# A change to a kernel

A Trainium2 kernel in raw Bass. Each change is traced through the code before it is run; then its result is given, and at the end why.

## The inputs

From the reference program:

~~~python
kernel_name = 'mk_gnn_resnorm_d1_gnn_r8_dc64ba'
_drawn_inputs = setup_inputs
def setup_inputs(seed: int=0):
    np.random.seed(seed)
    _w = jnp.asarray
    def _rec_inputs():
        import jax
        import jax.numpy as jnp
        _gk = jax.random.key(seed)
        x = -0.001812 + 1 * jax.random.normal(jax.random.fold_in(_gk, 1), (12500, 32), jnp.float32)
        _s = jax.random.randint(jax.random.fold_in(_gk, 2), (200000,), 0, 12500, jnp.int32)
        _d = jax.random.randint(jax.random.fold_in(_gk, 3), (200000,), 0, 12500, jnp.int32)
        _loop = jnp.arange(12500, dtype=jnp.int32)
        src = jnp.concatenate([_s, _d, _loop])
        dst = jnp.concatenate([_d, _s, _loop])
        _o = jnp.argsort(dst, stable=True)
        src = src[_o]
        dst = dst[_o]
        edge_attr_10 = jax.random.uniform(jax.random.fold_in(_gk, 12), (412500, 10), jnp.float32, 0.0, 0.999998)
        edge_attr_3 = 0.00158508 + 0.999651 * jax.random.normal(jax.random.fold_in(_gk, 13), (412500, 3), jnp.float32)
        edge_weight = jax.random.uniform(jax.random.fold_in(_gk, 14), (412500,), jnp.float32, 0.0, 0.999997)
        return (x, src, dst, edge_attr_10, edge_attr_3, edge_weight)
    x, src, dst, edge_attr_10, edge_attr_3, edge_weight = _rec_inputs()
    def _L0_gnn_setup():
        import jax, jax.numpy as jnp
        import numpy as np
        SQRT3 = 3.0 ** 0.5
        def _mlp(emb, w1, w2):
            h = jax.nn.relu(emb @ w1 / jnp.sqrt(jnp.float32(w1.shape[0])))
            return h @ w2 / jnp.sqrt(jnp.float32(w2.shape[0]))
        key = jax.random.key(seed)
        ks = jax.random.split(key, 10)
        N, E = (1250, 20000)
        x = jax.random.normal(ks[0], (N, 32), jnp.float32)
        edge_src = jax.random.randint(ks[1], (E,), 0, N)
        edge_dst = jax.random.randint(ks[2], (E,), 0, N)
        edge_vec = jax.random.normal(ks[3], (E, 3), jnp.float32)
        emb = jax.random.uniform(ks[4], (E, 10), jnp.float32)
        norm = jax.random.uniform(ks[5], (E,), jnp.float32)
        fc1_w1 = jax.random.normal(ks[6], (10, 16), jnp.float32)
        fc1_w2 = jax.random.normal(ks[7], (16, 512), jnp.float32)
        fc2_w1 = jax.random.normal(ks[8], (10, 16), jnp.float32)
        fc2_w2 = jax.random.normal(ks[9], (16, 384), jnp.float32)
        return dict(x=x, edge_src=edge_src, edge_dst=edge_dst, edge_vec=edge_vec, emb=emb, norm=norm, num_nodes=N, fc1_w1=fc1_w1, fc1_w2=fc1_w2, fc2_w1=fc2_w1, fc2_w2=fc2_w2)
    _L0_gnn_all = _L0_gnn_setup()
    _L0_gnn_in = {k: v for k, v in _L0_gnn_all.items() if k in ('fc1_w1', 'fc1_w2', 'fc2_w1', 'fc2_w2')}
    del _L0_gnn_all
    return {'x': x, 'src': src, 'dst': dst, 'edge_attr_10': edge_attr_10, 'edge_attr_3': edge_attr_3, 'edge_weight': edge_weight, 'L0_gnn_fc1_w1': _L0_gnn_in['fc1_w1'], 'L0_gnn_fc1_w2': _L0_gnn_in['fc1_w2'], 'L0_gnn_fc2_w1': _L0_gnn_in['fc2_w1'], 'L0_gnn_fc2_w2': _L0_gnn_in['fc2_w2']}
def setup_inputs(seed=0):
    import zlib
    import numpy as np
    out = dict(_drawn_inputs(seed))
    spreads = {}
    factors = {}
    for name, (base, spread) in spreads.items():
        noise = np.random.default_rng([zlib.crc32(name.encode()), seed]).standard_normal(out[name].shape)
        drawn = base * np.exp(spread * noise) if base else spread * noise
        out[name] = jnp.asarray(drawn.astype(out[name].dtype))
    for name, factor in factors.items():
        out[name] = (out[name] * factor).astype(out[name].dtype)
    return out
~~~

## The kernel

This version passes the check below. Parts that the changes do not touch are left out, as marked.

~~~python
from contextlib import ExitStack
import concourse.bass as bass
from concourse import mybir
P = 128
G = 8
SUPER = P * G
WINDOW = 64
C = 8
F = 32
H = 16
L1, L2 = 512, 384
PIECES = 6
KH = PIECES * H
EPS = 1e-5
ALU = mybir.AluOpType
ACT = mybir.ActivationFunctionType
AX = mybir.AxisListType
F32 = mybir.dt.float32
BF16 = mybir.dt.bfloat16
I32 = mybir.dt.int32
RMAX = bass.bass_isa.ReduceOp.max
def build_gnn_layer(nc, x, src, dst, emb_t, vec, weight, fc1_w1, fc1_w2, fc2_w1, fc2_w2, out):
    N = x.shape[0]
    E = src.shape[0]
    K1 = emb_t.shape[0]
    FULL = E // SUPER
    NS = FULL + (1 if E % SUPER else 0)
    REPEATED = NS * SUPER - E
    NB = -(-N // P)
    NW = -(-N // WINDOW)
    ACC = max(NB * P, NW * WINDOW) + WINDOW
    SCAN = -(-FULL // P)
# ... lines 33 to 36 left out
    def rows(ap, width):
        flat = ap[0:FULL * SUPER] if width == 1 else ap[0:FULL * SUPER, :]
        pat = "(s p t) -> s p t" if width == 1 else "(s p t) k -> s p (t k)"
        return flat.rearrange(pat, p=P, t=G)
    def last_rows(ap, width):
        flat = ap[E - SUPER:E] if width == 1 else ap[E - SUPER:E, :]
        pat = "(p t) -> p t" if width == 1 else "(p t) k -> p (t k)"
        return flat.rearrange(pat, t=G)
    src_rows, dst_rows, wgt_rows, vec_rows = rows(src, 1), rows(dst, 1), rows(weight, 1), rows(vec, 3)
    emb_cols = emb_t[:, 0:FULL * SUPER].rearrange("k (s e) -> s k e", e=SUPER)
    with ExitStack() as ctx:
        def sb(name, shape, dt=F32):
            return ctx.enter_context(nc.sbuf_tensor(name, shape, dt))
        def sem(name):
            return ctx.enter_context(nc.semaphore(name))
# ... lines 52 to 76 left out
        late = sb("late", [P, 2, G])
# ... lines 78 to 83 left out
        S = sb("S", [P, 2, G, 4 * C])
        V = sb("V", [P, 2, G, 3, 2 * C])
# ... lines 86 to 90 left out
        wa = sb("wa", [P, G, L1])
# ... lines 92 to 95 left out
        M = sb("M", [P, G, 2 * C])
        VT = sb("VT", [P, G, 3, C])
# ... lines 98 to 101 left out
        th = sb("th", [P, G, 2, C])
        gate = sb("gate", [P, G, C])
        q = sb("q", [P, G, 3, C])
        msg = sb("msg", [P, G, F])
# ... lines 106 to 112 left out
        pw = ctx.enter_context(nc.psum_tensor("pw", [P, 2, 2, 512], F32))
        pt = ctx.enter_context(nc.psum_tensor("pt", [KH, G, P], BF16))
        ph = ctx.enter_context(nc.psum_tensor("ph", [P, 512], F32))
        p1 = ctx.enter_context(nc.psum_tensor("p1", [P, 512], F32))
        p2 = ctx.enter_context(nc.psum_tensor("p2", [P, 512], F32))
        hid_ps = ph[:, 0:G * 2 * H].rearrange("p (t h) -> p t h", h=2 * H)
        vs_ps = p1[:, 0:G * 3 * C].rearrange("p (t k w) -> p t k w", k=3, w=C)
        st_ps = p1[:, G * 3 * C:G * 4 * C].rearrange("p (t w) -> p t w", w=C)
        gates_ps = p2[:, 0:G * 2 * C].rearrange("p (t a w) -> p t a w", a=2, w=C)
        scat_ps = p2[0:F, G * 2 * C:G * 2 * C + WINDOW]
        s_const = sem("s_const")
        s_w_in = sem("s_w_in")
        s_base_in = sem("s_base_in")
        s_scan_in = sem("s_scan_in")
        s_pre = sem("s_pre")
        s_parts = sem("s_parts")
# ... lines 129 to 131 left out
        s_excess = sem("s_excess")
        s_excess_all = sem("s_excess_all")
        s_general = sem("s_general")
        idx_in = [sem(f"idx_in{i}") for i in range(2)]
        emb_in = [sem(f"emb_in{i}") for i in range(2)]
        vec_in = [sem(f"vec_in{i}") for i in range(2)]
        late_in = [sem(f"late_in{i}") for i in range(2)]
        nodes_in = [[sem(f"nodes_in{i}{k}") for k in range(2)] for i in range(2)]
        vsq_done = sem("vsq_done")
        norm2_done = sem("norm2_done")
        inv_done = sem("inv_done")
        r_done = sem("r_done")
        sv_copied = sem("sv_copied")
# ... lines 145 to 147 left out
        hid_done = sem("hid_done")
# ... lines 149 to 154 left out
        wa_mm = sem("wa_mm")
        wa_out = sem("wa_out")
# ... lines 157 to 161 left out
        sv_done = sem("sv_done")
# ... lines 163 to 173 left out
        tanh_done = sem("tanh_done")
        gate_done = sem("gate_done")
        q_done = sem("q_done")
        msg_done = sem("msg_done")
# ... lines 178 to 181 left out
        acc_done = sem("acc_done")
# ... lines 183 to 192 left out
        class At:
            def __init__(self, b, d):
                self.b, self.par, self.half = b, d % 2, b + d // 2
                self.static = isinstance(b, int)
                self.d = d
            def n(self, per=1, more=0):
                return self.b * (2 * per) + (self.d * per + more)
            def k(self, per, more=0):
                return self.b * per + (per * (self.d // 2 + 1) + more)
            def before(self, by):
                return At(self.b, self.d - by)
            def index(self):
                return self.b * 2 + self.d
            def is_last(self):
                return self.static and 2 * self.b + self.d == NS - 1 and NS != FULL
        def wait(eng, semaphore, value):
            if isinstance(value, int) and value <= 0:
                return
            eng.wait_ge(semaphore, value)
        def periods(eng, body):
            first = 4
            pairs = (FULL - 2 - first) // 2
            for i in range(-1, first):
                body(At(0, i), i)
            with eng.Fori(0, pairs) as b:
                body(At(b + first // 2, 0), None)
                body(At(b + first // 2, 1), None)
            for i in range(first + 2 * pairs, NS + 2):
                body(At(i // 2, i % 2), i)
        def stage(at, by, i):
            if i is not None and not 0 <= i + by < NS:
                return None
            return At(at.b, at.d + by)
        block = ctx.enter_context(nc.Block())
        @block.sync
        def _(sp):
# ... lines 229 to 239 left out
            sp.dma_start(scan[0:1, SCAN * SUPER:(SCAN + 1) * SUPER],
                         dst[E - SUPER:E].rearrange("(a e) -> a e", a=1)).then_inc(s_scan_in, 16)
            sp.dma_start(w1[:, 0:H], fc1_w1).then_inc(s_w_in, 16)
            sp.dma_start(w1[:, H:2 * H], fc2_w1).then_inc(s_w_in, 16)
            sp.dma_start(w2[:, 0:L1], fc1_w2).then_inc(s_w_in, 16)
            sp.dma_start(w2[:, L1:L1 + L2], fc2_w2).then_inc(s_w_in, 16)
            def load(a):
                p, s = a.par, a.index()
                two = a.before(2)
                last = a.is_last()
                for k in range(2):
                    wait(sp, nodes_in[p][k], two.k(16 * G))
                sp.dma_start(idx[:, p, 0, :], last_rows(src, 1) if last else src_rows[s]).then_inc(idx_in[p], 16)
                sp.dma_start(idx[:, p, 1, :], last_rows(dst, 1) if last else dst_rows[s]).then_inc(idx_in[p], 16)
                wait(sp, hid_mm, two.n(1, 1))
                sp.dma_start(emb[:, p, :], emb_t[:, E - SUPER:E] if last else emb_cols[s]).then_inc(emb_in[p], 16)
                wait(sp, r_done, two.n(1, 1))
                sp.dma_start(vecs[:, p, :, :].rearrange("p t k -> p (t k)"),
                             last_rows(vec, 3) if last else vec_rows[s]).then_inc(vec_in[p], 16)
            def load_late(a):
                p, s = a.par, a.index()
                two = a.before(2)
                last = a.is_last()
                wait(sp, msg_done, two.n(2, 2))
                wait(sp, rel_raw_done, two.n(1, 1))
                sp.dma_start(late[:, p, :], last_rows(weight, 1) if last else wgt_rows[s]).then_inc(late_in[p], 16)
                sp.dma_start(late_dst[:, p, :], last_rows(dst, 1) if last else dst_rows[s]).then_inc(late_in[p], 16)
            load(At(0, 0))
            sp.wait_ge(s_parts, 1)
            for g, part in enumerate((0, 1, 2, 0, 1, 0)):
                sp.dma_start(w2_stack[H * g:H * g + H, :], w2_parts[:, part, :]).then_inc(s_stack, 16)
            def body(at, i):
                a = stage(at, 2, i)
                if a is not None:
                    load(a)
                a = stage(at, 1, i)
                if a is not None:
                    load_late(a)
            periods(sp, body)
            whole = N // NB
            sp.dma_start(xn[0:whole, :, :].rearrange("p b f -> p (b f)"),
                         x[0:whole * NB, :].rearrange("(p b) f -> p (b f)", b=NB)).then_inc(xn_in, 16)
            if N > whole * NB:
                sp.dma_start(xn[whole:whole + 1, 0:N - whole * NB, :].rearrange("p b f -> p (b f)"),
                             x[whole * NB:N, :].rearrange("(p b) f -> p (b f)", p=1)).then_inc(xn_in, 16)
            sp.wait_ge(post, 9)
            sp.dma_start(out[0:whole * NB, :].rearrange("(p b) f -> p (b f)", b=NB),
                         xn[0:whole, :, :].rearrange("p b f -> p (b f)")).then_inc(out_done, 16)
            if N > whole * NB:
                sp.dma_start(out[whole * NB:N, :].rearrange("(p b) f -> p (b f)", p=1),
                             xn[whole:whole + 1, 0:N - whole * NB, :].rearrange("p b f -> p (b f)")
                             ).then_inc(out_done, 16)
            sp.wait_ge(out_done, 32 if N > whole * NB else 16)
        @block.gpsimd
        def _(pool):
# ... lines 295 to 297 left out
            nc.gpsimd.memset(ones_row[:, :], 1.0).then_inc(s_const, 1)
            nc.gpsimd.iota(node_iota_i[:, :], pattern=[[1, WINDOW]], base=0, channel_multiplier=0).then_inc(s_const, 1)
            nc.gpsimd.iota(edge_iota_i[:, :], pattern=[[1, G]], base=0, channel_multiplier=G).then_inc(s_const, 1)
            nc.gpsimd.memset(xn[:, :, :], 0.0).then_inc(s_const, 1)
            pool.wait_ge(s_const, 7)
            for m in (identity, identity_bf):
                nc.gpsimd.affine_select(out=m[:, :], in_=m[:, :], compare_op=ALU.not_equal, fill=1.0, base=0,
                                        pattern=[[-1, P]], channel_multiplier=1).then_inc(s_const, 1)
            def gathers(a):
                p = a.par
                pool.wait_ge(idx_in[p], a.k(32))
                wait(pool, sv_copied, a.before(2).n(4, 4))
                pool.sem_inc(gathers_begun, 1)
                for side in range(2):
                    for t in range(G):
                        nc.gpsimd.indirect_dma_start(
                            nodes[:, p, t, side, :], None, x,
                            bass.IndirectOffsetOnAxis(ap=idx[:, p, side, t:t + 1], axis=0)
                        ).then_inc(nodes_in[p][side], 16)
            def inverse(a):
                pool.wait_ge(norm2_done, a.n(1, 1))
                wait(pool, r_done, a.n())
                nc.gpsimd.tensor_tensor(inv[:, :], norm2[:, :], minus_half[:, :], ALU.pow).then_inc(inv_done, 1)
            gathers(At(0, 0))
            pool.wait_ge(s_excess, 1)
            nc.gpsimd.partition_all_reduce(excess_all[:, :], excess_one[:, :], P, RMAX).then_inc(s_excess_all, 1)
            def body(at, i):
                a = stage(at, 1, i)
                if a is not None:
                    inverse(a)
                a = stage(at, 2, i)
                if a is not None:
                    gathers(a)
            periods(pool, body)
        @block.scalar
        def _(act):
            def rows_laid_out(a):
                p = a.par
                wait(act, p2_done, a.before(2).n(1, 1))
                for side in range(2):
                    act.wait_ge(nodes_in[p][side], a.k(16 * G))
                    c = slice(C * side, C * side + C)
                    nc.scalar.activation(S[:, p, :, c], nodes[:, p, :, side, 0:C], ACT.Copy).then_inc(sv_copied, 1)
                    nc.scalar.activation(V[:, p, :, :, c],
                                         nodes[:, p, :, side, C:F].rearrange("p t (u k) -> p t k u", k=3),
                                         ACT.Copy).then_inc(sv_copied, 1)
            def hidden(a):
                act.wait_ge(hid_mm, a.n(1, 1))
                wait(act, hid_rest_done, a.n())
                nc.scalar.activation(hid[:, :, :].rearrange("p (t l) h -> p t (l h)", l=2), hid_ps, ACT.Relu,
                                     scale=float(K1) ** -0.5).then_inc(hid_done, 1)
                act.wait_ge(hid_done, a.n(1, 1))
                wait(act, turned, a.n(2))
                parts = hid_parts[:, :, :].rearrange("p a (g h) -> p a g h", h=H)
                nc.scalar.activation(parts[:, :, 0:3, :], hid[:, :, :].unsqueeze(2).broadcast_to([P, 2 * G, 3, H]),
                                     ACT.Copy).then_inc(hid_a, 1)
                act.wait_ge(hid_rest_done, a.n(1, 1))
                nc.scalar.activation(parts[:, :, 3:5, :], hid_rest[:, :, :].unsqueeze(2).broadcast_to([P, 2 * G, 2, H]),
                                     ACT.Copy).then_inc(hid_b, 1)
            def turned_copies(a):
                for layer in range(2):
                    act.wait_ge(turned, a.n(2, layer + 1))
                    wait(act, (wa_mm, wb_mm)[layer], a.n(4, -4 * layer))
                    nc.scalar.activation(hid_t[:, layer and 1 + a.par, :, :], pt[:, :, :], ACT.Copy).then_inc(turned_out, 1)
            def weights_out(a, buf, width, made, taken, used):
                wait(act, used, a.n())
                for pair in range(G // 2):
                    act.wait_ge(made, a.n(4, pair + 1))
                    nc.scalar.activation(buf[:, 2 * pair:2 * pair + 2, :], pw[:, pair % 2, :, 0:width],
                                         ACT.Copy).then_inc(taken, 1)
            def tanhs(a):
                act.wait_ge(gates_sum, a.n(1, 1))
                wait(act, msg_done, a.n(2))
                nc.scalar.activation(th[:, :, :, :], gates_ps, ACT.Tanh).then_inc(tanh_done, 1)
            def body(at, i):
                one, two, three = stage(at, 1, i), stage(at, 0, i), stage(at, -1, i)
                if three is not None:
                    weights_out(three, wb, L2, wb_mm, wb_out, osum_done)
                if one is not None:
                    hidden(one)
                    turned_copies(one)
                    rows_laid_out(one)
                if three is not None:
                    tanhs(three)
                if one is not None:
                    weights_out(one, wa, L1, wa_mm, wa_out, sv_done)
            periods(act, body)
            act.wait_ge(post, 6)
            nc.scalar.activation(var[:, :], var[:, :], ACT.Sqrt).then_inc(root_done, 1)
        @block.tensor
        def _(pe):
            pe.wait_ge(s_const, 9)
            pe.wait_ge(s_base_row, 1)
            nc.tensor.matmul(ph[:, 0:NS], ones_row[:, :], base_row[:, :], start=True, stop=True).then_inc(s_base_ps, 1)
            pe.wait_ge(s_general, 1)
            pe.wait_ge(s_w_in, 64)
            pe.wait_ge(s_stack, 16 * PIECES)
            flag = nc.tensor.value_load(general[0:1, 0:1], min_val=0, max_val=1)
            def hidden(a):
                p = a.par
                pe.wait_ge(emb_in[p], a.k(16))
                wait(pe, hid_done, a.n())
                for t in range(G):
                    mm = nc.tensor.matmul(hid_ps[:, t, :], emb[:, p, t:SUPER:G], w1[:, :], start=True, stop=True)
                mm.then_inc(hid_mm, 1)
            def turn(a):
                pe.wait_ge(hid_a, a.n(1, 1))
                pe.wait_ge(hid_b, a.n(1, 1))
                pe.wait_ge(hid_c, a.n(1, 1))
                for layer in range(2):
                    wait(pe, turned_out, a.n(2, layer))
                    for t in range(G):
                        mm = nc.tensor.transpose(pt[:, t, :], hid_parts[:, 2 * t + layer, :], identity_bf[:, :])
                    mm.then_inc(turned, 1)
            def edge_weights(a, layer, other_taken):
                made, taken = ((wa_mm, wa_out), (wb_mm, wb_out))[layer]
                lo, width = ((0, L1), (L1, L2))[layer]
                pe.wait_ge(turned_out, a.n(2, layer + 1))
                wait(pe, *other_taken)
                for pair in range(G // 2):
                    if pair >= 2:
                        pe.wait_ge(taken, a.n(4, pair - 1))
                    for t in range(2):
                        mm = nc.tensor.matmul(pw[:, pair % 2, t, 0:width], hid_t[:, layer and 1 + a.par, 2 * pair + t, :],
                                              w2_stack[:, lo:lo + width], start=True, stop=True)
                    mm.then_inc(made, 1)
            def sums1(a):
                pe.wait_ge(pv_done, a.n(1, 1))
                wait(pe, vt_done, a.n())
                wait(pe, m_st, a.n())
                for u in range(2 * C):
                    mm = nc.tensor.matmul(vs_ps, identity[:, :], prod_v[:, :, :, u, :],
                                          start=(u == 0), stop=(u == 2 * C - 1))
                mm.then_inc(vs_sum, 1)
                pe.wait_ge(ps_done, a.n(1, 1))
                for u in range(4 * C):
                    mm = nc.tensor.matmul(st_ps, identity[:, :], prod_s[:, :, u, :],
                                          start=(u == 0), stop=(u == 4 * C - 1))
                mm.then_inc(st_sum, 1)
            def sums2(a, windows, more):
                pe.wait_ge(pg_done, a.n(1, 1))
                wait(pe, acc_done, a.n(windows, more))
                wait(pe, tanh_done, a.n())
                for u in range(2 * C):
                    mm = nc.tensor.matmul(gates_ps, identity[:, :], prod_g[:, :, :, u, :],
                                          start=(u == 0), stop=(u == 2 * C - 1))
                mm.then_inc(gates_sum, 1)
            def window(par):
                for t in range(G):
                    mm = nc.tensor.matmul(scat_ps, msg[:, t, :], hot[:, par, t, :], start=(t == 0), stop=(t == G - 1))
                mm.then_inc(scat_mm, 1)
            def scatter(a, is_general):
                pe.wait_ge(msg_done, a.n(2, 2))
                if not is_general:
                    pe.wait_ge(hot_done, a.n(1, 1))
                    wait(pe, acc_done, a.n())
                    window(a.par)
                    return
                pe.sem_inc(windows_begun_pe, 1)
                with pe.Fori(0, NW) as w:
                    pe.wait_ge(hot_done, a.n(NW, 1) + w)
                    pe.wait_ge(acc_done, a.n(NW, 1) + w)
                    window(a.par)
            def program(is_general):
                def body(at, i):
                    one, two, three, four = (stage(at, by, i) for by in (1, 0, -1, -2))
                    if four is not None:
                        scatter(four, is_general)
                    if three is not None:
                        edge_weights(three, 1, (wa_out, three.n(4, 8) if two is not None else three.n(4, 4)))
                    if one is not None:
                        hidden(one)
                    if two is not None:
                        sums1(two)
                    if one is not None:
                        turn(one)
                    if three is not None:
                        sums2(three, NW if is_general else 1, int(is_general))
                    if one is not None:
                        edge_weights(one, 0, (wb_out, one.n(4, -4)))
                periods(pe, body)
            with pe.If(flag == 0):
                program(False)
            with pe.If(flag != 0):
                pe.sem_inc(scat_mm, 1)
                program(True)
            pe.wait_ge(post, 1)
# ... lines 485 to 491 left out
        def _(dve):
            steps = [0]
            def done(ins):
                steps[0] += 1
                ins.then_inc(s_pre, 1)
                dve.wait_ge(s_pre, steps[0])
# ... lines 498 to 535 left out
            def lengths(a):
                p = a.par
                dve.wait_ge(vec_in[p], a.k(16))
                nc.vector.tensor_tensor(vsq[:, :, :], vecs[:, p, :, :], vecs[:, p, :, :], ALU.mult).then_inc(vsq_done, 1)
                dve.wait_ge(vsq_done, a.n(1, 1))
                wait(dve, inv_done, a.n())
                nc.vector.tensor_reduce(norm2[:, :], vsq[:, :, :], AX.X, ALU.add).then_inc(norm2_done, 1)
            def split(a):
                dve.wait_ge(hid_a, a.n(1, 1))
                wait(dve, hid_b, a.n())
                nc.vector.tensor_tensor(hid_rest[:, :, :], hid[:, :, :], hid_parts[:, :, 0:H],
                                        ALU.subtract).then_inc(hid_rest_done, 1)
            def split_again(a):
                dve.wait_ge(hid_b, a.n(1, 1))
                nc.vector.tensor_tensor(hid_parts[:, :, KH - H:KH], hid_rest[:, :, :], hid_parts[:, :, 3 * H:4 * H],
                                        ALU.subtract).then_inc(hid_c, 1)
            def directions(a):
                p = a.par
                dve.wait_ge(inv_done, a.n(1, 1))
                dve.wait_ge(vec_in[p], a.k(16))
                nc.vector.tensor_tensor(r[:, p, :, :], vecs[:, p, :, :],
                                        inv[:, :].unsqueeze(2).broadcast_to([P, G, 3]), ALU.mult).then_inc(r_done, 1)
                dve.wait_ge(r_done, a.n(1, 1))
                dve.wait_ge(sv_copied, a.n(4, 4))
                nc.vector.tensor_tensor(vr[:, :, :, :], V[:, p, :, :, :],
                                        r[:, p, :, :].unsqueeze(3).broadcast_to([P, G, 3, 2 * C]),
                                        ALU.mult).then_inc(vr_done, 1)
            def vdots(a):
                dve.wait_ge(vr_done, a.n(1, 1))
                nc.vector.tensor_reduce(S[:, a.par, :, 2 * C:4 * C], vr[:, :, :, :].rearrange("p t k u -> p t u k"),
                                        AX.X, ALU.add).then_inc(vdot_done, 1)
            def products1(a):
                p = a.par
                dve.wait_ge(wa_out, a.n(4, 4))
                wait(dve, vs_sum, a.n())
                nc.vector.tensor_tensor(
                    prod_v[:, :, :, :, :],
                    wa[:, :, 384:L1].rearrange("p t (u w) -> p t u w", w=C).unsqueeze(2).broadcast_to([P, G, 3, 2 * C, C]),
                    V[:, p, :, :, :].unsqueeze(4).broadcast_to([P, G, 3, 2 * C, C]), ALU.mult).then_inc(pv_done, 1)
                vdots(a)
                dve.wait_ge(vdot_done, a.n(1, 1))
                wait(dve, st_sum, a.n())
                nc.vector.tensor_tensor(
                    prod_s[:, :, :, :], wa[:, :, 0:256].rearrange("p t (u w) -> p t u w", w=C),
                    S[:, p, :, :].unsqueeze(3).broadcast_to([P, G, 4 * C, C]), ALU.mult).then_inc(ps_done, 1)
                third = wa[:, :, 256:384].rearrange("p t (u w) -> p t u w", w=C)
                nc.vector.tensor_tensor(
                    third, third, S[:, p, :, 0:2 * C].unsqueeze(3).broadcast_to([P, G, 2 * C, C]),
                    ALU.mult).then_inc(p2_done, 1)
            def sv_sum(a):
                dve.wait_ge(p2_done, a.n(1, 1))
                nc.vector.tensor_reduce(sv[:, :, :], wa[:, :, 256:384].rearrange("p t (u w) -> p t w u", w=C),
                                        AX.X, ALU.add).then_inc(sv_done, 1)
            def destinations(a, is_general):
                p = a.par
                dve.wait_ge(late_in[p], a.k(32))
                first = 0.0 if is_general else base[:, bass.ds(a.index(), 1)] if not a.static else base[:, a.index():a.index() + 1]
                nc.vector.tensor_scalar(rel_raw[:, :], late_dst[:, p, :], first, None, ALU.subtract).then_inc(rel_raw_done, 1)
                dve.wait_ge(rel_raw_done, a.n(1, 1))
            def destinations_kept(a):
                p = a.par
                if a.is_last():
                    nc.vector.scalar_tensor_tensor(rel[:, p, :], rel_raw[:, :], 1.0, fresh[:, :], ALU.add,
                                                   ALU.mult).then_inc(rel_kept, 1)
                    dve.wait_ge(rel_kept, 1)
                    nc.vector.tensor_scalar(rel[:, p, :], rel[:, p, :], -1.0, None, ALU.add).then_inc(rel_done, 1)
                else:
                    nc.vector.tensor_copy(rel[:, p, :], rel_raw[:, :]).then_inc(rel_done, 1)
            def one_hot(par):
                return nc.vector.tensor_tensor(
                    hot[:, par, :, :], node_iota[:, :].unsqueeze(1).broadcast_to([P, G, WINDOW]),
                    rel[:, par, :].unsqueeze(2).broadcast_to([P, G, WINDOW]), ALU.is_equal)
            def products2(a):
                dve.wait_ge(wb_out, a.n(4, 4))
                dve.wait_ge(m_st, a.n(1, 1))
                dve.wait_ge(m_vd, a.n(1, 1))
                wait(dve, gates_sum, a.n())
                for half in range(2):
                    ins = nc.vector.tensor_tensor(
                        prod_g[:, :, half, :, :],
                        wb[:, :, 128 * half:128 * half + 128].rearrange("p t (u w) -> p t u w", w=C),
                        M[:, :, :].unsqueeze(3).broadcast_to([P, G, 2 * C, C]), ALU.mult)
                ins.then_inc(pg_done, 1)
                nc.vector.tensor_tensor(
                    prod_o[:, :, 0:3, :, :],
                    wb[:, :, 320:L2].rearrange("p t (u w) -> p t u w", w=C).unsqueeze(2).broadcast_to([P, G, 3, C, C]),
                    VT[:, :, :, :].unsqueeze(4).broadcast_to([P, G, 3, C, C]), ALU.mult).then_inc(po_done, 1)
                nc.vector.tensor_tensor(
                    prod_o[:, :, 3, :, :], wb[:, :, 256:320].rearrange("p t (u w) -> p t u w", w=C),
                    M[:, :, 0:C].unsqueeze(3).broadcast_to([P, G, C, C]), ALU.mult).then_inc(po_done, 1)
            def sums2(a):
                dve.wait_ge(po_done, a.n(2, 2))
                nc.vector.tensor_reduce(
                    osum[:, :, :, :].rearrange("p t k w -> p (t k) w"),
                    prod_o[:, :, :, :, :].rearrange("p t k u w -> p (t k) w u"), AX.X, ALU.add).then_inc(osum_done, 1)
            def between(a):
                p = a.par
                rb = r[:, p, :, :].unsqueeze(3).broadcast_to([P, G, 3, C])
                dve.wait_ge(sv_done, a.n(1, 1))
                wait(dve, po_done, a.n(2))
                nc.vector.tensor_tensor(VT[:, :, :, :], sv[:, :, :].unsqueeze(2).broadcast_to([P, G, 3, C]), rb,
                                        ALU.mult).then_inc(vt_part, 1)
                dve.wait_ge(vs_sum, a.n(1, 1))
                dve.wait_ge(st_sum, a.n(1, 1))
                dve.wait_ge(vt_part, a.n(1, 1))
                nc.vector.tensor_tensor(VT[:, :, :, :], VT[:, :, :, :], vs_ps, ALU.add).then_inc(vt_done, 1)
                dve.wait_ge(vt_done, a.n(1, 1))
                nc.vector.tensor_tensor(vtr[:, :, :, :], VT[:, :, :, :], rb, ALU.mult).then_inc(vtr_done, 1)
                nc.vector.tensor_copy(M[:, :, 0:C], st_ps).then_inc(m_st, 1)
                dve.wait_ge(vtr_done, a.n(1, 1))
                nc.vector.tensor_reduce(M[:, :, C:2 * C], vtr[:, :, :, :].rearrange("p t k w -> p t w k"), AX.X,
                                        ALU.add).then_inc(m_vd, 1)
            def messages(a, windows, more):
                p = a.par
                rb = r[:, p, :, :].unsqueeze(3).broadcast_to([P, G, 3, C])
                wb_ = late[:, p, :].unsqueeze(2).broadcast_to([P, G, C])
                dve.wait_ge(osum_done, a.n(1, 1))
                nc.vector.tensor_tensor(q[:, :, :, :], osum[:, :, 3, :].unsqueeze(2).broadcast_to([P, G, 3, C]), rb,
                                        ALU.mult).then_inc(q_done, 1)
                dve.wait_ge(late_in[p], a.k(32))
                dve.wait_ge(tanh_done, a.n(1, 1))
                nc.vector.tensor_tensor(gate[:, :, :], th[:, :, 1, :], wb_, ALU.mult).then_inc(gate_done, 1)
                dve.wait_ge(q_done, a.n(2, 1))
                nc.vector.tensor_tensor(q[:, :, :, :], q[:, :, :, :], osum[:, :, 0:3, :], ALU.add).then_inc(q_done, 1)
                wait(dve, scat_mm, a.n(windows, more))
                nc.vector.tensor_tensor(msg[:, :, 0:C], th[:, :, 0, :], wb_, ALU.mult).then_inc(msg_done, 1)
                dve.wait_ge(q_done, a.n(2, 2))
                dve.wait_ge(gate_done, a.n(1, 1))
                nc.vector.tensor_tensor(
                    msg[:, :, C:F].rearrange("p t (w k) -> p t k w", k=3), q[:, :, :, :],
                    gate[:, :, :].unsqueeze(2).broadcast_to([P, G, 3, C]), ALU.mult).then_inc(msg_done, 1)
            def add_window(first):
                cols = acc[0:F, bass.ds(first, WINDOW)]
                return nc.vector.tensor_tensor(cols, cols, scat_ps, ALU.add)
            def scatter(a, is_general):
                if not is_general:
                    dve.wait_ge(scat_mm, a.n(1, 1))
                    wait(dve, acc_done, a.n())
                    first = nc.vector.value_load(base_i[0:1, bass.ds(a.index(), 1)], min_val=0, max_val=N - 1)
                    add_window(first).then_inc(acc_done, 1)
                    return
                dve.wait_ge(rel_done, a.n(1, 1))
                dve.sem_inc(windows_begun_dve, 1)
                with dve.Fori(0, NW) as w:
                    dve.wait_ge(scat_mm, a.n(NW, 1) + w)
                    dve.wait_ge(rel_moved, a.n(NW, 1) + w)
                    one_hot(a.par).then_inc(hot_done, 1)
                    dve.wait_ge(hot_done, a.n(NW, 1) + w)
                    nc.vector.tensor_scalar(rel[:, a.par, :], rel[:, a.par, :], -float(WINDOW), None,
                                            ALU.add).then_inc(rel_moved, 1)
                    dve.wait_ge(scat_mm, a.n(NW, 2) + w)
                    add_window(w * WINDOW).then_inc(acc_done, 1)
            def program(is_general):
                def body(at, i):
                    one, two, three, four = (stage(at, by, i) for by in (1, 0, -1, -2))
                    if four is not None and is_general:
                        scatter(four, is_general)
                    if one is not None:
                        lengths(one)
                    if two is not None:
                        directions(two)
                        products1(two)
                    if one is not None:
                        split(one)
                    if two is not None:
                        sv_sum(two)
                    if four is not None and not is_general:
                        scatter(four, is_general)
                    if two is not None:
                        destinations(two, is_general)
                        destinations_kept(two)
                    if one is not None:
                        split_again(one)
                    if two is not None and not is_general:
                        dve.wait_ge(rel_done, two.n(1, 1))
                        wait(dve, scat_mm, two.n(1, -1))
                        one_hot(two.par).then_inc(hot_done, 1)
                    if three is not None:
                        products2(three)
                        sums2(three)
                    if two is not None:
                        between(two)
                    if three is not None:
                        messages(three, NW if is_general else 1, int(is_general))
                periods(dve, body)
            with dve.If(flag == 0):
                program(False)
            with dve.If(flag != 0):
                dve.sem_inc(acc_done, 1)
                dve.sem_inc(rel_moved, 1)
                program(True)
            after = [0]
            def then(ins):
                after[0] += 1
                ins.then_inc(post, 1)
                dve.wait_ge(post, after[0])
            then(nc.vector.memset(mean[:, :], 0.0))
            dve.wait_ge(turn_acc, 1)
            dve.wait_ge(xn_in, 32 if N > (N // NB) * NB else 16)
            banks = (pw[:, 0, 0, :], pw[:, 0, 1, :], pw[:, 1, 0, :], pw[:, 1, 1, :], ph[:, :], p1[:, :], p2[:, :])
            per = 512 // F
# ... lines 737 to 741 left out
            then(nc.vector.tensor_reduce(mean[:, :], xn[:, :, :], AX.X, ALU.add))
            nc.vector.tensor_scalar(mean[:, :], mean[:, :], 1.0 / F, None, ALU.mult).then_inc(s_pre, 1)
            dve.wait_ge(s_pre, steps[0] + 1)
            then(nc.vector.tensor_tensor(xn[:, :, :], xn[:, :, :], mean[:, :].unsqueeze(2).broadcast_to([P, NB, F]),
# ... lines 746 to 765 left out
def kernel(x, src, dst, edge_attr_10, edge_attr_3, edge_weight,
# ... lines 767 to 776 left out
    args = [nc.dram_tensor(k, a.shape, mybir.dt.from_np(a.dtype), kind="ExternalInput").ap()
            for k, a in arrays.items()]
    args.append(nc.dram_tensor("out", arrays["in_x"].shape, F32, kind="ExternalOutput").ap())
# ... lines 780 to 783 left out
~~~

## The check

Each version is built for the chip and then run in the instruction-level simulator with its race detector on. The run must end, and the outputs must be finite and agree with the reference within bounds. A version can fail by a data race, a semaphore race, a deadlock, NaN or inf, wrong values, a read of memory that it has not written, or a refusal by the build. The simulator fills memory that was never written with NaN and refuses most reads of bytes that still belong to an earlier tile. The race detector takes semaphore waits and drains, with what follows from them, as order. Queue order serves between TensorE's matmuls and transposes, except in the row-tile case below; on another engine it does not order a compute instruction's write after an earlier compute instruction's read, whatever the distance. It also counts as data races, when nothing orders them, two engines on one PSUM bank and 32-partition quadrant, reads included; two matmuls from different row tiles of one tiling mode into one bank and quadrant; and two Pool instructions in which different Q7 cores both read or both write the same 16 partitions, the cores being counted from each operand's start partition. A wait on an engine's compute instruction covers its earlier compute instructions. Most reads of SBUF or PSUM bytes last written under another tensor's name are refused, padding included.

## Change 1, to the kernel above

~~~diff
--- before.py
+++ after.py
@@ -119,7 +119,7 @@
         vs_ps = p1[:, 0:G * 3 * C].rearrange("p (t k w) -> p t k w", k=3, w=C)
         st_ps = p1[:, G * 3 * C:G * 4 * C].rearrange("p (t w) -> p t w", w=C)
         gates_ps = p2[:, 0:G * 2 * C].rearrange("p (t a w) -> p t a w", a=2, w=C)
-        scat_ps = p2[0:F, G * 2 * C:G * 2 * C + WINDOW]
+        scat_ps = ph[0:F, G * 2 * H:G * 2 * H + WINDOW]
         s_const = sem("s_const")
         s_w_in = sem("s_w_in")
         s_base_in = sem("s_base_in")
@@ -135,6 +135,7 @@
         idx_in = [sem(f"idx_in{i}") for i in range(2)]
         emb_in = [sem(f"emb_in{i}") for i in range(2)]
         vec_in = [sem(f"vec_in{i}") for i in range(2)]
+        wgt_in = [sem(f"wgt_in{i}") for i in range(2)]
         late_in = [sem(f"late_in{i}") for i in range(2)]
         nodes_in = [[sem(f"nodes_in{i}{k}") for k in range(2)] for i in range(2)]
         vsq_done = sem("vsq_done")
@@ -211,8 +212,8 @@
             eng.wait_ge(semaphore, value)
         def periods(eng, body):
             first = 4
-            pairs = (FULL - 2 - first) // 2
-            for i in range(-1, first):
+            pairs = (FULL - 3 - first) // 2
+            for i in range(-2, first):
                 body(At(0, i), i)
             with eng.Fori(0, pairs) as b:
                 body(At(b + first // 2, 0), None)
@@ -243,38 +244,36 @@
             sp.dma_start(w1[:, H:2 * H], fc2_w1).then_inc(s_w_in, 16)
             sp.dma_start(w2[:, 0:L1], fc1_w2).then_inc(s_w_in, 16)
             sp.dma_start(w2[:, L1:L1 + L2], fc2_w2).then_inc(s_w_in, 16)
-            def load(a):
-                p, s = a.par, a.index()
-                two = a.before(2)
-                last = a.is_last()
+            def load_early(a):
+                p, s, two, last = a.par, a.index(), a.before(2), a.is_last()
                 for k in range(2):
                     wait(sp, nodes_in[p][k], two.k(16 * G))
                 sp.dma_start(idx[:, p, 0, :], last_rows(src, 1) if last else src_rows[s]).then_inc(idx_in[p], 16)
                 sp.dma_start(idx[:, p, 1, :], last_rows(dst, 1) if last else dst_rows[s]).then_inc(idx_in[p], 16)
                 wait(sp, hid_mm, two.n(1, 1))
                 sp.dma_start(emb[:, p, :], emb_t[:, E - SUPER:E] if last else emb_cols[s]).then_inc(emb_in[p], 16)
+            def load_vectors(a):
+                p, s, two, last = a.par, a.index(), a.before(2), a.is_last()
                 wait(sp, r_done, two.n(1, 1))
                 sp.dma_start(vecs[:, p, :, :].rearrange("p t k -> p (t k)"),
                              last_rows(vec, 3) if last else vec_rows[s]).then_inc(vec_in[p], 16)
-            def load_late(a):
-                p, s = a.par, a.index()
-                two = a.before(2)
-                last = a.is_last()
+            def load_weights(a):
+                p, s, two, last = a.par, a.index(), a.before(2), a.is_last()
                 wait(sp, msg_done, two.n(2, 2))
+                sp.dma_start(late[:, p, :], last_rows(weight, 1) if last else wgt_rows[s]).then_inc(wgt_in[p], 16)
+            def load_destinations(a):
+                p, s, two, last = a.par, a.index(), a.before(2), a.is_last()
                 wait(sp, rel_raw_done, two.n(1, 1))
-                sp.dma_start(late[:, p, :], last_rows(weight, 1) if last else wgt_rows[s]).then_inc(late_in[p], 16)
                 sp.dma_start(late_dst[:, p, :], last_rows(dst, 1) if last else dst_rows[s]).then_inc(late_in[p], 16)
-            load(At(0, 0))
+            load_early(At(0, 0))
             sp.wait_ge(s_parts, 1)
             for g, part in enumerate((0, 1, 2, 0, 1, 0)):
                 sp.dma_start(w2_stack[H * g:H * g + H, :], w2_parts[:, part, :]).then_inc(s_stack, 16)
             def body(at, i):
-                a = stage(at, 2, i)
-                if a is not None:
-                    load(a)
-                a = stage(at, 1, i)
-                if a is not None:
-                    load_late(a)
+                for load, ahead in ((load_early, 3), (load_vectors, 2), (load_destinations, 1), (load_weights, 0)):
+                    a = stage(at, ahead, i)
+                    if a is not None:
+                        load(a)
             periods(sp, body)
             whole = N // NB
             sp.dma_start(xn[0:whole, :, :].rearrange("p b f -> p (b f)"),
@@ -318,7 +317,6 @@
                 pool.wait_ge(norm2_done, a.n(1, 1))
                 wait(pool, r_done, a.n())
                 nc.gpsimd.tensor_tensor(inv[:, :], norm2[:, :], minus_half[:, :], ALU.pow).then_inc(inv_done, 1)
-            gathers(At(0, 0))
             pool.wait_ge(s_excess, 1)
             nc.gpsimd.partition_all_reduce(excess_all[:, :], excess_one[:, :], P, RMAX).then_inc(s_excess_all, 1)
             def body(at, i):
@@ -370,12 +368,14 @@
                 wait(act, msg_done, a.n(2))
                 nc.scalar.activation(th[:, :, :, :], gates_ps, ACT.Tanh).then_inc(tanh_done, 1)
             def body(at, i):
-                one, two, three = stage(at, 1, i), stage(at, 0, i), stage(at, -1, i)
+                zero, one, three = stage(at, 2, i), stage(at, 1, i), stage(at, -1, i)
                 if three is not None:
                     weights_out(three, wb, L2, wb_mm, wb_out, osum_done)
                 if one is not None:
-                    hidden(one)
                     turned_copies(one)
+                if zero is not None:
+                    hidden(zero)
+                if one is not None:
                     rows_laid_out(one)
                 if three is not None:
                     tanhs(three)
@@ -393,10 +393,11 @@
             pe.wait_ge(s_w_in, 64)
             pe.wait_ge(s_stack, 16 * PIECES)
             flag = nc.tensor.value_load(general[0:1, 0:1], min_val=0, max_val=1)
-            def hidden(a):
+            def hidden(a, windows, more):
                 p = a.par
                 pe.wait_ge(emb_in[p], a.k(16))
                 wait(pe, hid_done, a.n())
+                wait(pe, acc_done, a.n(windows, more - 4 * windows))
                 for t in range(G):
                     mm = nc.tensor.matmul(hid_ps[:, t, :], emb[:, p, t:SUPER:G], w1[:, :], start=True, stop=True)
                 mm.then_inc(hid_mm, 1)
@@ -434,9 +435,8 @@
                     mm = nc.tensor.matmul(st_ps, identity[:, :], prod_s[:, :, u, :],
                                           start=(u == 0), stop=(u == 4 * C - 1))
                 mm.then_inc(st_sum, 1)
-            def sums2(a, windows, more):
+            def sums2(a):
                 pe.wait_ge(pg_done, a.n(1, 1))
-                wait(pe, acc_done, a.n(windows, more))
                 wait(pe, tanh_done, a.n())
                 for u in range(2 * C):
                     mm = nc.tensor.matmul(gates_ps, identity[:, :], prod_g[:, :, :, u, :],
@@ -448,6 +448,8 @@
                 mm.then_inc(scat_mm, 1)
             def scatter(a, is_general):
                 pe.wait_ge(msg_done, a.n(2, 2))
+                ahead = a.n(1, 5)
+                pe.wait_ge(hid_done, min(ahead, NS) if a.static else ahead)
                 if not is_general:
                     pe.wait_ge(hot_done, a.n(1, 1))
                     wait(pe, acc_done, a.n())
@@ -460,21 +462,21 @@
                     window(a.par)
             def program(is_general):
                 def body(at, i):
-                    one, two, three, four = (stage(at, by, i) for by in (1, 0, -1, -2))
-                    if four is not None:
-                        scatter(four, is_general)
+                    zero, one, two, three, four = (stage(at, by, i) for by in (2, 1, 0, -1, -2))
                     if three is not None:
                         edge_weights(three, 1, (wa_out, three.n(4, 8) if two is not None else three.n(4, 4)))
                     if one is not None:
-                        hidden(one)
+                        turn(one)
+                    if zero is not None:
+                        hidden(zero, NW if is_general else 1, int(is_general))
                     if two is not None:
                         sums1(two)
-                    if one is not None:
-                        turn(one)
-                    if three is not None:
-                        sums2(three, NW if is_general else 1, int(is_general))
+                    if four is not None:
+                        scatter(four, is_general)
                     if one is not None:
                         edge_weights(one, 0, (wb_out, one.n(4, -4)))
+                    if three is not None:
+                        sums2(three)
                 periods(pe, body)
             with pe.If(flag == 0):
                 program(False)
@@ -588,7 +590,7 @@
                                         AX.X, ALU.add).then_inc(sv_done, 1)
             def destinations(a, is_general):
                 p = a.par
-                dve.wait_ge(late_in[p], a.k(32))
+                dve.wait_ge(late_in[p], a.k(16))
                 first = 0.0 if is_general else base[:, bass.ds(a.index(), 1)] if not a.static else base[:, a.index():a.index() + 1]
                 nc.vector.tensor_scalar(rel_raw[:, :], late_dst[:, p, :], first, None, ALU.subtract).then_inc(rel_raw_done, 1)
                 dve.wait_ge(rel_raw_done, a.n(1, 1))
@@ -645,20 +647,22 @@
                 dve.wait_ge(vtr_done, a.n(1, 1))
                 nc.vector.tensor_reduce(M[:, :, C:2 * C], vtr[:, :, :, :].rearrange("p t k w -> p t w k"), AX.X,
                                         ALU.add).then_inc(m_vd, 1)
-            def messages(a, windows, more):
-                p = a.par
-                rb = r[:, p, :, :].unsqueeze(3).broadcast_to([P, G, 3, C])
-                wb_ = late[:, p, :].unsqueeze(2).broadcast_to([P, G, C])
+            def vectors_out(a):
+                rb = r[:, a.par, :, :].unsqueeze(3).broadcast_to([P, G, 3, C])
                 dve.wait_ge(osum_done, a.n(1, 1))
+                wait(dve, msg_done, a.n(2))
                 nc.vector.tensor_tensor(q[:, :, :, :], osum[:, :, 3, :].unsqueeze(2).broadcast_to([P, G, 3, C]), rb,
                                         ALU.mult).then_inc(q_done, 1)
-                dve.wait_ge(late_in[p], a.k(32))
-                dve.wait_ge(tanh_done, a.n(1, 1))
-                nc.vector.tensor_tensor(gate[:, :, :], th[:, :, 1, :], wb_, ALU.mult).then_inc(gate_done, 1)
                 dve.wait_ge(q_done, a.n(2, 1))
                 nc.vector.tensor_tensor(q[:, :, :, :], q[:, :, :, :], osum[:, :, 0:3, :], ALU.add).then_inc(q_done, 1)
+            def messages(a, windows, more):
+                p = a.par
+                weights = late[:, p, :].unsqueeze(2).broadcast_to([P, G, C])
+                dve.wait_ge(wgt_in[p], a.k(16))
+                dve.wait_ge(tanh_done, a.n(1, 1))
+                nc.vector.tensor_tensor(gate[:, :, :], th[:, :, 1, :], weights, ALU.mult).then_inc(gate_done, 1)
                 wait(dve, scat_mm, a.n(windows, more))
-                nc.vector.tensor_tensor(msg[:, :, 0:C], th[:, :, 0, :], wb_, ALU.mult).then_inc(msg_done, 1)
+                nc.vector.tensor_tensor(msg[:, :, 0:C], th[:, :, 0, :], weights, ALU.mult).then_inc(msg_done, 1)
                 dve.wait_ge(q_done, a.n(2, 2))
                 dve.wait_ge(gate_done, a.n(1, 1))
                 nc.vector.tensor_tensor(
@@ -687,36 +691,38 @@
                     add_window(w * WINDOW).then_inc(acc_done, 1)
             def program(is_general):
                 def body(at, i):
-                    one, two, three, four = (stage(at, by, i) for by in (1, 0, -1, -2))
-                    if four is not None and is_general:
-                        scatter(four, is_general)
+                    zero, one, two, three, four = (stage(at, by, i) for by in (2, 1, 0, -1, -2))
+                    windows = NW if is_general else 1
                     if one is not None:
                         lengths(one)
                     if two is not None:
                         directions(two)
                         products1(two)
-                    if one is not None:
-                        split(one)
+                    if zero is not None:
+                        split(zero)
                     if two is not None:
                         sv_sum(two)
-                    if four is not None and not is_general:
-                        scatter(four, is_general)
+                    if four is not None:
+                        messages(four, windows, int(is_general))
+                        if is_general:
+                            scatter(four, is_general)
                     if two is not None:
                         destinations(two, is_general)
                         destinations_kept(two)
-                    if one is not None:
-                        split_again(one)
+                    if zero is not None:
+                        split_again(zero)
+                    if three is not None:
+                        products2(three)
+                        sums2(three)
+                        vectors_out(three)
+                    if two is not None:
+                        between(two)
+                    if four is not None and not is_general:
+                        scatter(four, is_general)
                     if two is not None and not is_general:
                         dve.wait_ge(rel_done, two.n(1, 1))
                         wait(dve, scat_mm, two.n(1, -1))
                         one_hot(two.par).then_inc(hot_done, 1)
-                    if three is not None:
-                        products2(three)
-                        sums2(three)
-                    if two is not None:
-                        between(two)
-                    if three is not None:
-                        messages(three, NW if is_general else 1, int(is_general))
                 periods(dve, body)
             with dve.If(flag == 0):
                 program(False)
~~~

### Trace

1. The hunks in order.
- `scat_ps` moves from bank `p2` to `ph`, columns 256 to 319, partitions 0 to 31.
- New semaphores `wgt_in`.
- `periods`: `pairs` uses `FULL - 3 - first`, and the prologue starts at -2.
- sync: `load` and `load_late` become four loads, 3, 2, 1 and 0 periods ahead.
- gpsimd: the `gathers(At(0, 0))` before the periods goes.
- scalar: `hidden` now takes stage +2, and `turned_copies(one)` comes before it.
- tensor: `hidden` also waits on `acc_done`; `sums2` loses that wait; `scatter` waits on `hid_done`; the body is reordered, with `sums2(three)` last.
- vector: `destinations` waits for 16; `messages` is split into `vectors_out` and `messages`; the body is reordered, with messages for stage -2.

2. Trip counts. E = 412500, SUPER = 1024, so FULL = 402 and NS = 403. `pairs` = 395 // 2 = 197. The prologue runs i = -2 to 3, the loop covers 4 to 397, and the tail covers 398 to 404. The furthest stage in the loop is 397 + 3 = 400, still a full block. The tail ends at 404, whose stage -2 is 402, the last block. The first trip i = -2 gives `load_early(1)`, `load_vectors(0)` and `gathers(0)`, so the removed call is replaced. The counts hold.

3. Bank `ph`: can the scatter meet a read of `hid_ps`? In body i, `scatter` of a = i-2 waits for `a.n(1, 5)` = i+3 on `hid_done`, which is the relu of block i+2, the newest one PE has produced. `hidden` of i+2 waits on `acc_done` for (i+2) - 4 = i-2, so `add_window` of block i-3 has finished. In the general case the value is (i-2)·196 + 1, with the extra 1 from `dve.sem_inc(acc_done, 1)`. The vector read of block i-2 follows `scat_mm`, which follows that relu. Both directions are ordered, and the PE groups are never interleaved. The static form `min(ahead, NS)` stays reachable.

4. Bank `p2` now holds only `gates_ps`. Its writer waits for `tanh_done` of the previous block, so the removed `acc_done` wait is not needed there.

5. Hidden chain buffers. ACT `hidden(i+2)` writes `hid` after `hid_rest_done` reaches i+2, and `split` itself waited for `hid_a`, so both earlier readers are covered. `hid_parts` is rewritten after `turned` reaches 2(i+2), meaning both layers of block i+1 are transposed. `hid_t` slots are 0 for layer 0, and 1 + parity for layer 1; the copy of block i+1 waits for `wb_mm` 4i, the last use of that parity. These close.

6. Sync loads. `load_weights(i)` waits for `msg_done` of block i-2 and signals its own `wgt_in`. `late_in` now receives one DMA of 16 per block and is awaited as `a.k(16)`. Each semaphore has at most one such transfer per parity outstanding before its consumer, because the following load waits on that consumer's increment. `load_early` waits for the gathers and for `hid_mm`. No fault.

7. Vector buffers. `vectors_out(i-1)` writes `q` after `wait(dve, msg_done, a.n(2))`, so messages of i-2 have read it. `osum` is rewritten in body i+1 after `messages` awaited `q_done` at `a.n(2, 2)`. `th` is rewritten after `msg_done` reaches 2(i-1). No race appears.

8. Does each engine's order permit progress? The first bodies, PE side:
- i = -2: `hidden(0)`.
- i = -1: `turn(0)`, `hidden(1)`, `edge_weights(0, 0)`.
- i = 0: `turn(1)`, `hidden(2)`, `sums1(0)`, `edge_weights(1, 0)`.
- i = 1: `edge_weights(0, 1)`, `turn(2)`, `hidden(3)`, `sums1(1)`, `edge_weights(2, 0)`, then `sums2(0)`.

ACT side at i = 1: `weights_out(0, wb)`, `turned_copies(2)`, `hidden(3)`, `rows_laid_out(2)`, `tanhs(0)`, then `weights_out(2, wa)`.

Bodies -2 to 0 have no block three, so in bodies -1 and 0 ACT passes straight to `weights_out(one, wa)` and PE gets its buffers back. After i = 0, `wa_out` is 8.

9. Body 1 in detail. In `edge_weights(2, 0)`, pairs 0 and 1 of `pw` are written. At pair 2, `if pair >= 2: pe.wait_ge(taken, a.n(4, pair - 1))` asks `wa_out` for 2·4 + 1 = 9. Only ACT's `weights_out(2, wa, ...)` raises it past 8. Could ACT be there already? Its queue has `tanhs(0)` first, which does `act.wait_ge(gates_sum, a.n(1, 1))`, value 1. Only the last matmul of PE's `sums2` increments `gates_sum`, and `sums2(0)` now comes after `edge_weights(2, 0)` in PE's stream. PE waits for 9 on `wa_out`, ACT waits for 1 on `gates_sum`; each increment lies behind the other engine's wait.

10. Could either be relieved otherwise? `pw` has two pair slots and a block has G // 2 = 4 pairs, so pair 2 always needs an evacuation. The diff leaves ACT's `tanhs` before the `wa` copies. In the old PE order `sums2(three)` came before `edge_weights(one, 0)`, which matched ACT. Instructions on ACT do not overtake: the Trainium skill's tensor engine page gives ScalarE a strict FIFO, and TensorE's reorder window only pulls weight loads ahead, never matmuls. The flag branch does not matter, since `program(False)` and `program(True)` share this order.

11. The other engines follow. Vector in body 1 can finish products of block 0, then in body 2 its `directions(2)` and `messages(0)` need `wa_out` and `tanh_done`, which never come. Sync and gpsimd stall behind vector.

12. Weighing. Bank sharing, load splitting and buffer reuse all close in what is printed. No increment of `gates_sum` or `wa_out` is expected from the unprinted lines, as the printed helpers own both. The circular wait between PE and ACT in body i = 1 is met on every schedule, before any scatter runs. The forecast is a deadlock.

Verdict before the run: it deadlocks (chance of passing: 2 in 100).

### Result

The version deadlocked.

~~~text
DeadlockException: Deadlock detected!
simulate(): machine quiescent with 41 timeline(s) still parked — deadlock:
  core 0 I-117: parked on SemWait { wait: SyncWait { sync_type: semaphore, id: 163, ant_name: Some("msg_done"), wait_mode: sem_ge_imm, wait_value: Some(2), wait_reg: None }, receive_overhead_ns: 0 }
  core 0 I-1679: parked on SemWait { wait: SyncWait { sync_type: semaphore, id: 142, ant_name: Some("wa_out"), wait_mode: sem_ge_imm, wait_value: Some(9), wait_reg: None }, receive_overhead_ns: 29 }
  core 0 I-5004: parked on SemWait { wait: SyncWait { sync_type: semaphore, id: 142, ant_name: Some("wa_out"), wait_mode: sem_ge_imm, wait_value: Some(12), wait_reg: None }, receive_overhead_ns: 11 }
[cut]
~~~

## Trying a fix

Step 9 found it: `wa_out` at 9 is PE's wait in `edge_weights(2, 0)`. The 12 is vector's in `products1(2)`, and `msg_done` at 2 is sync's in `load_weights(2)`. ACT's `gates_sum` line is cut. Moving `tanhs` last keeps the new PE order.

~~~diff
--- before.py
+++ after.py
@@ -378,8 +378,8 @@
                 if one is not None:
                     rows_laid_out(one)
+                if one is not None:
+                    weights_out(one, wa, L1, wa_mm, wa_out, sv_done)
                 if three is not None:
                     tanhs(three)
-                if one is not None:
-                    weights_out(one, wa, L1, wa_mm, wa_out, sv_done)
             periods(act, body)
             act.wait_ge(post, 6)
~~~

ACT now empties `pw` before it waits for `gates_sum`, so PE reaches `sums2(three)`. The `sv_done` that those copies need comes from vector's `sv_sum(two)`, which precedes `messages(four)` and needs only the previous body's tanh. The tanh is next read one body later, and `th` and `p2` keep their waits. The risk is a race in the reordered pipeline that the early deadlock hid; the printed waits appear to close. Chance of passing: 88 in 100.

The patched version passed the check.

The run confirms that the crossed waits were the fault and that the reordered pipeline passes; it was not run on a chip. The patch cures it, adding no wait, but the tanh now queues behind the `wa` copies. The forecast's "needs only the previous body's tanh" is too narrow: `sv_sum(two)` waits on `p2_done` and follows `split(zero)`, which waits on `hid_a`. Swapping TensorE's last two stages was an untested alternative.

## Why change 1 failed

The rule: the waits, together with the order of each engine's queue, must close no cycle, over however many engines and bodies. Here two engines closed one within a body, since neither queue lets the needed instruction overtake. The rule comes from the code's waits plus the queue rules of the tensor engine page in step 10. The kernel before the change was protected by `sums2(three)` standing before `edge_weights(one, 0, ...)`. A chip would hang too (not run).

The trace in hindsight. Steps 9 and 10 decided it, and they hold.

Step 11 is false in "`directions(2)` and `messages(0)` need `wa_out` and `tanh_done`": `directions` waits on `inv_done`, `vec_in`, `r_done` and `sv_copied`. The wait on `wa_out` is in `products1(2)`, so VectorE stops before `messages(0)`.

The counts of step 2 recount correctly: 197 pairs and the tail 398 to 404. So does the general case's 196 windows. The trace named no second fault. Step 4's "now holds only `gates_ps`" is true of the periods alone: the closing part lists `p2[:, :]` in `banks`. The pass of the patched version supports the closings of steps 3 to 7 under the checker, for the one branch of `flag` that the run took. Step 12 guessed that left-out lines do not raise the two semaphores; the deadlock agrees.

To carry over. When stages are reordered on one engine of a software pipeline, list each peer engine's order of the matching waits and increments in one body and the bodies beside it, and check any stage that needs its buffer drained midway, as `edge_weights` does at pair 2.
